# A change to a kernel

A Trainium2 kernel in raw Bass. Each change is traced through the code before it is run; then its result is given, and at the end why.

## The inputs

From the reference program:

~~~python
kernel_name = 'mk_conv_preact_d2_conv_nchw384_r2_e15f68'
~~~

The reference program's inputs, by name, type and shape:

~~~text
x: float32 [16, 192, 32, 32]
L0_conv_in_proj_w: float32 [844, 192]
L0_conv_conv_w: float32 [448, 1, 3, 3]
L0_conv_conv_b: float32 [448]
L0_conv_dt_bias: float32 [12]
L0_conv_A_log: float32 [12]
L0_conv_D: float32 [12]
L0_conv_norm_w: float32 [384]
L0_conv_norm_b: float32 [384]
L0_conv_out_proj_w: float32 [192, 384]
L1_conv_W_proj: float32 [416, 192]
L1_conv_b_proj: float32 [416]
L1_conv_A_log: float32 [192, 16]
L1_conv_D: float32 [192]
L1_conv_dt_bias: float32 [192]
L1_conv_W_out: float32 [192, 192]
L1_conv_b_out: float32 [192]
~~~

## The kernel

This version passes the check below. Parts that the changes do not touch are left out, as marked.

~~~python
from contextlib import ExitStack
import concourse.bass as bass
from concourse import mybir
ALU = mybir.AluOpType
ACT = mybir.ActivationFunctionType
F32 = mybir.dt.float32
BF16 = mybir.dt.bfloat16
AX_X = mybir.AxisListType.X
P = 128
B, C, H, W = 16, 192, 32, 32
L = H * W
Q = 128
NCH = L // Q
CB_ = C - P
GROUP = 6
NG = C // GROUP
GEPS = 1e-5
LEPS = 1e-5
DI = 384
NS = 32
NH = 12
HD = 32
XM = DI // P
CONVD = DI + 2 * NS
PROJ0 = 2 * DI + 2 * NS + NH
ZD = DI + NH
HPB = 4
NRB = NH // HPB
MASKED = -1e30
S1 = 16
PROJ1 = 2 * C + 2 * S1
DG = P // S1
NDG = C // DG
HALF = L // 2
CPH = HALF // Q
UNITS = 2 * NDG
SLOTS = UNITS
# ... lines 38 to 50 stand in the diff
MID = 1
P1_TILES = (("dA", 0), ("xdB", 0), ("xdB", 1), ("xA", 0), ("B", 0), ("C", 0), ("dA", 1), ("xA", 1), ("B", 1), ("C", 1))
EARLY = 6
RING = 4
MID_STORE_AT = 8
YQ = 2
YG = NDG // YQ
class Signal:
    def __init__(self, sem, per_image):
        self.sem, self.per_image = sem, per_image
    def at(self, n, k):
        return n * self.per_image + k
# ... lines 63 to 69 left out
def build(nc, scratch, x_d, inw_d, cw_d, cb_d, dtb_d, alog0_d, d0_d, nw_d, nb_d, outw_d,
          wp_d, bp_d, alog1_d, d1_d, dtb1_d, wo_d, bo_d, out_d):
    with ExitStack() as ctx:
        def sb(name, shape, dt=F32):
            return ctx.enter_context(nc.sbuf_tensor(name, shape, dt))
        def sem(name):
            return ctx.enter_context(nc.semaphore(name))
        def sig(name, per_image):
            return Signal(sem(name), per_image)
# ... lines 79 to 85 stand in the diff
        P1_BANKS = (3, 4, 5, 6, 7, 0, 5, 6, 7, 5)
        ident = sb("ident", [P, P])
        identb = sb("identb", [P, P], BF16)
        upper = sb("upper", [P, P])
        ones = sb("ones", [P, P])
# ... lines 91 to 95 left out
        wt0a = sb("wt0a", [P, PROJ0])
        wt0b = sb("wt0b", [CB_, PROJ0])
        wo0 = sb("wo0", [P, XM, C])
        wt1a = sb("wt1a", [P, WCOLS])
        wt1b = sb("wt1b", [CB_ + 2, WCOLS])
# ... lines 101 to 106 stand in the diff
        aneg0 = sb("aneg0", [P, NH])
        dcol = sb("dcol", [P, XM])
        diagd = sb("diagd", [P, XM, P])
        nwc = sb("nwc", [P, XM])
        nbc = sb("nbc", [P, XM])
        aneg1 = sb("aneg1", [P, NDG])
        d1c = sb("d1c", [P, 2])
        boc = sb("boc", [P, 2])
# ... lines 115 to 126 left out
        cpad = [sb(f"cpad{m}", [P, H + 2, W + 2]) for m in range(XM)]
        bcpad = sb("bcpad", [P, H // 2 + 2, W + 2])
        xs = [sb(f"xs{m}", [P, L]) for m in range(XM)]
        bcacc = sb("bcacc", [P, HALF])
        bs = sb("bs", [NS, L])
        cs_ = sb("cs_", [NS, L])
# ... lines 133 to 143 left out
        xtok = sb("xtok", [P, 2, DI + NS])
        cbt = sb("cbt", [P, 2, Q])
        att = sb("att", [P, 2, NH, Q])
        xw = sb("xw", [P, 2, DI])
        state = sb("state", [NS, DI])
# ... lines 149 to 154 left out
        yzt = sb("yzt", [P, 2, XM, Q])
        x1a = [sb(f"x1a{p}", [P, L]) for p in range(2)]
        x1b = [sb(f"x1b{p}", [CB_, L]) for p in range(2)]
        xcm = [sb(f"xcm{p}", [P, 3, HALF]) for p in range(2)]
        brep = [sb(f"brep{p}", [P, L]) for p in range(2)]
        crep = [sb(f"crep{p}", [P, L]) for p in range(2)]
        delta = sb("delta", [P, 3, HALF])
        u1 = sb("u1", [P, 3, HALF])
        drep = sb("drep", [P, RING, HALF])
        urep = sb("urep", [P, RING, HALF])
        decay = sb("decay", [P, 2, HALF])
        hst = sb("hst", [P, 3, HALF])
# ... lines 167 to 174 stand in the diff
        s_const = sem("constants_made")
        s_pool = sem("pool_constants")
        s_wload = sem("weights_loaded")
        s_wps = sem("weight_transposed")
        s_wev = sem("weight_copied")
        s_prep = sem("weights_prepared")
# ... lines 181 to 189 left out
        fill_copied = sig("fill_copied", FILLS)
        conv_done = sig("conv_done", len(CONV_GROUPS))
        silu_done = sig("silu_done", 2 * XM + 4)
# ... lines 193 to 208 left out
        row_ps = sig("row_ps", NCH * NRB)
        row_exp = sig("row_exp", NCH * NRB)
# ... lines 211 to 228 left out
        p1_copied = sig("p1_copied", 10)
# ... lines 230 to 236 left out
        delta_read = [sig(f"delta_read{k}", 16 * UNITS // RING) for k in range(RING)]
        u_read = [sig(f"u_read{k}", 16 * UNITS // RING) for k in range(RING)]
        w_made = sig("w_made", UNITS)
        decay_ready = sig("decay_ready", UNITS)
        scanned = sig("scanned", UNITS)
        carried = sig("carried", NDG)
        hc_ready = sig("hc_ready", UNITS)
# ... lines 244 to 252 stand in the diff
        dve_mid_steps = sig("dve_mid_steps", DVE_MID_STEPS)
        act_mid_steps = sig("act_mid_steps", ACT_MID_STEPS)
        block = ctx.enter_context(nc.Block())
        def bc(ap, shape):
            return ap.to_broadcast(shape)
        def chunk_at(s, stage):
            c, odd = divmod(s - SSD_AT - stage, 2)
# ... lines 260 to 268 left out
        nat0 = attv[:, 0:7 * C].rearrange("p (r c) -> p r c", c=C)
        nato = attv[:, 7 * C:11 * C].rearrange("p (r c) -> p r c", c=DI)
        natp = attv[:, 11 * C:15 * C].rearrange("p (r c) -> p r c", c=C)
        natw = y0[:, 0, :].rearrange("p (r c) -> p r c", c=C)
        jobs = []
        for r in range(7):
            n = min(P, PROJ0 - r * P)
            parts = [(0, n, r * P if r < 3 else ZD + (r - 3) * P)]
            if r == 6:
                parts = [(0, 2 * NS, ZD + DI), (2 * NS, NH, DI)]
            for c0, kn, dst in ((0, P, wt0a), (P, CB_, wt0b)):
                jobs.append((nat0[0:n, r, c0:c0 + kn], n, kn, [(dst[0:kn, d:d + w], s, w) for s, w, d in parts]))
        for r in range(2):
            n = P if r == 0 else CB_
            for m in range(XM):
                jobs.append((nato[0:n, r, m * P:(m + 1) * P], n, P, [(wo0[:, m, r * P:r * P + n], 0, n)]))
        for r in range(4):
            n = min(P, PROJ1 - r * P)
            for c0, kn, dst in ((0, P, wt1a), (P, CB_, wt1b)):
                outs = [(dst[0:kn, r * P:r * P + n], 0, n)]
                if r == 1:
                    outs = [(dst[0:kn, P:P + CB_], 0, CB_), (dst[0:kn, COL_D:COL_D + CB_], CB_, CB_)]
                if r == 2:
                    outs = [(dst[0:kn, COL_D + CB_:COL_D + P], 0, CB_), (dst[0:kn, COL_DB:COL_DB + CB_], CB_, CB_)]
                if r == 3:
                    outs = [(dst[0:kn, d:d + P].rearrange("p (n d) -> p n d", d=DG), s0, S1) for s0, d in ((0, COL_B), (S1, COL_C))]
# ... lines 295 to 306 left out
        def _(sp):
            n = [0]
            def load(dst, src):
                sp.dma_start(dst, src, allow_slow_non_contiguous=True).then_inc(s_wload, 16)
                n[0] += 1
            def load_x(k):
                sp.dma_start(xa[:, :], x_d[k, 0:P, :]).then_inc(x_loaded.sem, 16)
                sp.dma_start(xb[:, :], x_d[k, P:C, :]).then_inc(x_loaded.sem, 16)
# ... lines 315 to 325 left out
            for h in range(2):
                load(cw[h * 2 * NS:(h + 1) * 2 * NS, XM, :], cw_d[DI:CONVD, :])
                load(cb[h * 2 * NS:(h + 1) * 2 * NS, XM:XM + 1], cb_d[DI:CONVD].rearrange("(p a) -> p a", a=1))
# ... lines 329 to 336 left out
            load(d1c[:, 0:1], d1_d[0:P].rearrange("(p a) -> p a", a=1))
            for h in range(2):
                load(d1c[h * CB_:(h + 1) * CB_, 1:2], d1_d[P:C].rearrange("(p a) -> p a", a=1))
            sp.wait_ge(s_const, 1)
            load(boc[:, 0:1], bo_d[0:P].rearrange("(p a) -> p a", a=1))
            load(boc[0:CB_, 1:2], bo_d[P:C].rearrange("(p a) -> p a", a=1))
            bp = bp_d.rearrange("(a n) -> a n", a=1)
            for d, s0, w in ((0, 0, C), (COL_D, C, P), (COL_DB, C + P, CB_)):
                load(wt1b[CB_:CB_ + 1, d:d + w], bp[:, s0:s0 + w])
            load(bbc[CB_:CB_ + 1, :], bp[:, 2 * C:2 * C + 2 * S1])
# ... lines 347 to 349 left out
            def keep(par, which, src, piece, done):
                if piece == MID:
                    for h in range(2):
                        sp.dma_start(scratch[par, which, P:C, h * HALF:(h + 1) * HALF],
                                     src[h * CB_:(h + 1) * CB_, MID, :]).then_inc(done.sem, 16)
                else:
                    h = piece // 2
                    sp.dma_start(scratch[par, which, 0:P, h * HALF:(h + 1) * HALF], src[:, piece, :]).then_inc(done.sem, 16)
            def read_repeated(b, i, par, prev):
                hf, g = i // NDG, i % NDG
                if i == 0:
                    sp.wait_ge(kept_first.sem, kept_first.at(b, 16 * 6))
                elif i >= RING or prev:
                    sp.wait_ge(scanned.sem, scanned.at(b, i - RING + 1))
                for which, (dst, read) in enumerate(((drep, delta_read), (urep, u_read))):
                    if which == 1 and i == NDG - 1:
                        sp.wait_ge(kept_second.sem, kept_second.at(b, 16 * 2))
                    src = scratch[par, which, g * DG:(g + 1) * DG, hf * HALF:(hf + 1) * HALF]
# ... lines 368 to 375 stand in the diff
                        if s == MID_STORE_AT:
                            sp.wait_ge(delta_ready.sem, delta_ready.at(b, 2))
                            keep(par, 0, delta, 2, kept_second)
                            sp.wait_ge(u1_second.sem, u1_second.at(b, 1))
                            keep(par, 1, u1, 2, kept_second)
                        read_repeated(b, s, par, end)
                    if load_next and s == PRE_AT + RING:
                        sp.wait_ge(x1_ready.sem, x1_ready.at(b + 1, 2 * NCH))
                        load_x(b + 2)
                if first:
                    sp.wait_ge(delta_ready.sem, delta_ready.at(b + 1, 1))
                    for piece in (0, MID):
                        keep(1 - par, 0, delta, piece, kept_first)
                    sp.wait_ge(u1_first.sem, u1_first.at(b + 1, 1))
                    for piece in (0, MID):
# ... lines 391 to 393 left out
            with sp.Fori(0, (B - 4) // 2) as i:
# ... lines 395 to 400 left out
            sp.wait_ge(stored.sem, B * 32)
        @block.gpsimd
        def _(pool):
# ... lines 404 to 409 left out
            nc.gpsimd.memset(boc[:, :], 0.0).then_inc(s_const, 1)
            pool.wait_ge(s_const, 1)
            made_before(nc.gpsimd.memset(xnb[CB_:CB_ + 2, :], 1.0))
            for t in (ident, identb, maskneg):
# ... lines 414 to 436 left out
            pool.wait_ge(s_prep, PREPS)
# ... lines 438 to 440 left out
            def scaled_x(n, c):
# ... lines 442 to 446 left out
                nc.gpsimd.tensor_tensor(xw[:, c % 2, :].rearrange("p (h d) -> p h d", d=HD),
                                        xtok[:, c % 2, 0:DI].rearrange("p (h d) -> p h d", d=HD),
                                        bc(wend[:, c, :].unsqueeze(2), [P, NH, HD]), ALU.mult).then_inc(xw_ready.sem, 1)
            def attention(n, c, h0, h1):
                pool.wait_ge(row_exp.sem, row_exp.at(n, NRB * c + h1 // HPB))
                pool.wait_ge(cbt_copied.sem, cbt_copied.at(n, c + 1))
                a = att[:, c % 2, h0:h1, :]
                nc.gpsimd.tensor_tensor(a, a, bc(cbt[:, c % 2, :].unsqueeze(1), [P, h1 - h0, Q]),
                                        ALU.mult).then_inc(att_ready.sem, 1)
# ... lines 456 to 475 left out
            def second_half(n, s, par):
                if s == 4:
                    pool.wait_ge(delta_ready.sem, delta_ready.at(n, 2))
                    nc.gpsimd.tensor_tensor(u1[:, 2, :], delta[:, 2, :], xcm[par][:, 2, :], ALU.mult).then_inc(u1_second.sem, 1)
            def states_by_c(n, i, par, prev):
                hf = i // NDG
                pool.wait_ge(scanned.sem, scanned.at(n, i + 1))
                if i == 0:
                    pool.wait_ge(p1_copied.sem, p1_copied.at(n, EARLY))
                if i == NDG:
                    pool.wait_ge(p1_copied.sem, p1_copied.at(n, 10))
                if i >= 2 or prev:
                    pool.wait_ge(y_sum_ps.sem, y_sum_ps.at(n, i - 1))
                nc.gpsimd.tensor_tensor(hc[:, i % 2, :], hst[:, i % 3, :], crep[par][:, hf * HALF:(hf + 1) * HALF],
                                        ALU.mult).then_inc(hc_ready.sem, 1)
# ... lines 491 to 503 left out
        def _(act):
            nc.scalar.preload_act_table_set(EXP_LN)
            for j, (_, n, kn, outs) in enumerate(jobs):
                act.wait_ge(s_wps, j + 1)
                for dst, s, w in outs:
# ... lines 509 to 511 left out
                    nc.scalar.copy(dst, src).then_inc(s_wev, 1)
# ... lines 513 to 518 left out
            act.wait_ge(s_prep, PREPS)
            def copy_fill(n, k):
                ps = bank[FILL_BANKS[k % 3]]
                act.wait_ge(fill_ps.sem, fill_ps.at(n, k + 1))
                if k == 6:
                    ins = nc.scalar.copy(dtx[:, :, :].rearrange("p c h -> p (c h)"), ps[:, 0:NCH * NH])
                elif k == 4:
                    ins = nc.scalar.copy(bcpad[:, 1:17, 1:W + 1], ps[:, :].rearrange("p (r w) -> p r w", w=W))
                elif k == 5:
                    nc.scalar.copy(bcpad[0:64, 17, 1:W + 1], ps[0:64, 0:W])
                    ins = nc.scalar.copy(bcpad[64:P, 0, 1:W + 1], ps[64:P, 0:W])
                else:
                    m, h = FILL_TILES[k]
                    ins = nc.scalar.copy(cpad[m][:, 1 + 16 * h:17 + 16 * h, 1:W + 1],
                                         ps[:, :].rearrange("p (r w) -> p r w", w=W))
                ins.then_inc(fill_copied.sem, 1)
            def exp_rows(n, c, r):
                act.wait_ge(row_ps.sem, row_ps.at(n, NRB * c + r + 1))
# ... lines 537 to 540 left out
                for k in range(HPB):
                    h = HPB * r + k
                    ins = nc.scalar.activation(att[:, c % 2, h, :], bank[ROW_BANKS[r]][:, k * Q:(k + 1) * Q], ACT.Exp,
                                               bias=ncs[:, c, h:h + 1])
                ins.then_inc(row_exp.sem, 1)
            def first_block(n, s, step, par, last, again):
                for k, at in enumerate(FILL_AT):
                    if s == at + 1:
                        copy_fill(n, k)
                if s == 10:
# ... lines 551 to 553 left out
                    act.wait_ge(dte_ready.sem, dte_ready.at(n, 1))
                    nc.scalar.activation(dtl[:, :, :], dte[:, :, :], ACT.Ln, bias=1.0).then_inc(dtl_ready.sem, 1)
                if s == 12:
                    act.wait_ge(csum_ready.sem, csum_ready.at(n, 1))
# ... lines 558 to 576 stand in the diff
                    if c >= 2:
                        act.wait_ge(o0_ps.sem, o0_ps.at(n, c - 1))
                    for m in range(XM):
                        ins = nc.scalar.activation(yzt[:, c % 2, m, :], bank[B_CBT][:, (m + 1) * Q:(m + 2) * Q],
                                                   ACT.Identity, bias=nbc[:, m:m + 1], scale=nwc[:, m:m + 1])
# ... lines 582 to 587 left out
                if c >= 0:
# ... lines 589 to 593 left out
                    nc.scalar.copy(xtok[:, c % 2, :], bank[B_XY][:, 0:DI + NS]).then_inc(xt_copied.sem, 1)
                    act.wait_ge(cb_ps.sem, cb_ps.at(n, c + 1))
                    if c >= 2:
                        act.wait_ge(att_ready.sem, att_ready.at(n, 2 * (c - 1)))
                    nc.scalar.copy(cbt[:, c % 2, :], bank[B_CBT][:, 0:Q]).then_inc(cbt_copied.sem, 1)
                for k in range(EARLY):
                    if s == PRE_AT + P1_AT[k] + 1:
# ... lines 601 to 612 stand in the diff
                if what == "xdB":
                    rows_h = slice(h * CB_, (h + 1) * CB_)
                    nc.scalar.copy(xcm[par][rows_h, MID, :], ps[0:CB_, :])
                    nc.scalar.copy(delta[rows_h, MID, :], ps[CB_:P, :]).then_inc(p1_copied.sem, 1)
                else:
                    dst = {"dA": delta[:, PIECE[h], :], "xA": xcm[par][:, PIECE[h], :],
                           "B": brep[par][:, h * HALF:(h + 1) * HALF], "C": crep[par][:, h * HALF:(h + 1) * HALF]}[what]
                    nc.scalar.copy(dst, ps[:, :]).then_inc(p1_copied.sem, 1)
            def softplus_parts(n, h, step):
                cc = slice(0, 2) if h == 0 else slice(2, 3)
                act.wait_ge(p1_copied.sem, p1_copied.at(n, 3 if h == 0 else EARLY + 1))
# ... lines 624 to 627 left out
                nc.scalar.activation(sp_l[:, cc, :], sp_e[:, cc, :], ACT.Ln, bias=1.0).then_inc(spl_ready.sem, 1)
# ... lines 629 to 636 left out
                        copy_projected(n, k, par, False, False)
            def copy_y(n, q, prev):
                hf, k = q // YQ, q % YQ
                act.wait_ge(y_sum_ps.sem, y_sum_ps.at(n, YG * (q + 1)))
                if q == 0 and prev:
# ... lines 642 to 651 stand in the diff
                        first_block(b + 1, s, step, 1 - par, scan, end)
                    if scan:
                        read = delta_read[s % RING]
                        act.wait_ge(read.sem, read.at(b, 16 * (s // RING + 1)))
                        if s >= 2 or end:
                            act.wait_ge(scanned.sem, scanned.at(b, s - 1))
                        g = s % NDG
                        nc.scalar.activation(decay[:, s % 2, :], drep[:, s % RING, :], ACT.Exp,
                                             scale=aneg1[:, g:g + 1]).then_inc(decay_ready.sem, 1)
                        if 2 <= s < NDG + 2:
                            act.wait_ge(scanned.sem, scanned.at(b, s - 1))
                            nc.scalar.copy(carry[:, s - 2:s - 1], hst[:, (s - 2) % 3, HALF - 1:HALF]).then_inc(carried.sem, 1)
                        for q in range(2 * YQ - 1):
                            if s == YG * (q + 1) + 2:
                                copy_y(b, q, end)
# ... lines 667 to 672 stand in the diff
        def _(dve):
            dve.wait_ge(s_const, 2)
            nc.vector.tensor_reduce(sel[:, :], ident[:, :].rearrange("p (n d) -> p d n", d=DG), AX_X, ALU.add).then_inc(s_prep, 1)
            dve.wait_ge(s_wload, 16 * NLOADS)
# ... lines 677 to 682 stand in the diff
            def channel_stats(t, k, n, h):
                return nc.vector.bn_stats(st[0:n, k, h, :], t[:, h * HALF:(h + 1) * HALF])
            def channel_moments():
                nc.vector.memset(spare[:, :], 0.0)
                nc.vector.bn_aggr(mv[:, 0, :], st[:, 0, :, :].rearrange("p a s -> p (a s)")).then_inc(stats_ready.sem, 1)
                nc.vector.bn_aggr(mv[0:CB_, 1, :], st[0:CB_, 1, :, :].rearrange("p a s -> p (a s)")).then_inc(stats_ready.sem, 1)
            def group_deviation(n, g, step):
                dve.wait_ge(gmean_ps.sem, gmean_ps.at(n, g + 1))
                step(nc.vector.tensor_scalar(gm[:, :], bank[3][:, 0:2], 1.0 / GROUP, None, ALU.mult))
                step(nc.vector.tensor_tensor(gd[:, :], mv[:, :, 0], gm[:, :], ALU.subtract))
                step(nc.vector.tensor_tensor(gd[:, :], gd[:, :], gd[:, :], ALU.mult))
                nc.vector.tensor_tensor(gq[:, :], gd[:, :], mv[:, :, 1], ALU.add).then_inc(gdev_ready.sem, 1)
            def group_variance(n, g):
                dve.wait_ge(gvar_ps.sem, gvar_ps.at(n, g + 1))
                nc.vector.tensor_scalar(gv[:, :], bank[4][:, 0:2], 1.0 / GROUP, GEPS, ALU.mult, ALU.add).then_inc(gve_ready.sem, 1)
            def normalise_groups(n, g, ta, tb):
                dve.wait_ge(grstd_ready.sem, grstd_ready.at(n, g + 1))
                nc.vector.tensor_scalar(xna[:, :], ta, gm[:, 0:1], gr[:, 0:1], ALU.subtract, ALU.mult).then_inc(xn_ready.sem, 1)
                nc.vector.tensor_scalar(xnb[0:CB_, :], tb, gm[0:CB_, 1:2], gr[0:CB_, 1:2],
                                        ALU.subtract, ALU.mult).then_inc(xn_ready.sem, 1)
# ... lines 703 to 711 stand in the diff
                if t == 0:
                    ins = nc.vector.tensor_scalar(accv, win, cw[:, m, 0:1], None, ALU.mult)
                else:
                    ins = nc.vector.scalar_tensor_tensor(accv, win, cw[:, m, t:t + 1], accv, ALU.mult, ALU.add)
                if t < 8:
                    step(ins)
                else:
                    ins.then_inc(conv_done.sem, 1)
            def softplus(v, e, l, u, out, step):
                step(nc.vector.tensor_scalar(u, e, 1.0, None, ALU.add))
                step(nc.vector.scalar_tensor_tensor(u, u, -1.0, e, ALU.add, ALU.subtract))
                step(nc.vector.tensor_tensor(u, l, u, ALU.subtract))
                return nc.vector.scalar_tensor_tensor(out, v, 0.0, u, ALU.max, ALU.add)
            def carry_state(n, c, step):
                sv = state[:, :].rearrange("p (h d) -> p h d", d=HD)
                dve.wait_ge(state_ps.sem, state_ps.at(n, c + 1))
                if c == 0:
                    nc.vector.tensor_copy(state[:, :], bank[B_STATE][0:NS, 0:DI]).then_inc(state_ready.sem, 1)
                    return
                step(nc.vector.tensor_tensor(sv, sv, bc(cexp[0:NS, 1, c, :].unsqueeze(2), [NS, NH, HD]), ALU.mult))
                nc.vector.tensor_tensor(state[:, :], state[:, :], bank[B_STATE][0:NS, 0:DI], ALU.add).then_inc(state_ready.sem, 1)
            def from_state(n, c):
                dve.wait_ge(inter_ps.sem, inter_ps.at(n, c))
                nc.vector.tensor_tensor(yint[:, c % 2, :].rearrange("p (h d) -> p h d", d=HD),
                                        bank[B_STATE][:, 0:DI].rearrange("p (h d) -> p h d", d=HD),
                                        bc(cexp[:, 0, c, :].unsqueeze(2), [P, NH, HD]), ALU.mult).then_inc(yint_ready.sem, 1)
            def chunk_output(n, c, step):
# ... lines 739 to 743 left out
                else:
                    dve.wait_ge(yint_ready.sem, yint_ready.at(n, c))
                    ins = nc.vector.tensor_tensor(y0[:, c % 2, :], yint[:, c % 2, :], bank[B_XY][:, 0:DI], ALU.add)
# ... lines 747 to 751 left out
                nc.vector.tensor_scalar(lve[:, c % 2:c % 2 + 1], lmv[:, c % 2, 1:2], LEPS, None, ALU.add).then_inc(lve_ready.sem, 1)
            def normalise(n, c):
                dve.wait_ge(lrs_ready.sem, lrs_ready.at(n, c + 1))
                nc.vector.tensor_scalar(y0[:, c % 2, :], y0[:, c % 2, :], lmv[:, c % 2, 0:1], lrs[:, c % 2:c % 2 + 1],
                                        ALU.subtract, ALU.mult).then_inc(ynorm_ready.sem, 1)
            def gate(n, c):
# ... lines 758 to 760 left out
                nc.vector.tensor_tensor(yz, yz, bank[B_GATE][:, 0:DI], ALU.mult).then_inc(gated.sem, 1)
            def residual(n, c, par):
                dve.wait_ge(o0_ps.sem, o0_ps.at(n, c + 1))
                t = slice(c * Q, (c + 1) * Q)
                nc.vector.tensor_tensor(x1a[par][:, t], bank[B_OUT][:, 0:Q], xa[:, t], ALU.add).then_inc(x1_ready.sem, 1)
                nc.vector.tensor_tensor(x1b[par][:, t], bank[B_OUT][0:CB_, Q:2 * Q], xb[:, t], ALU.add).then_inc(x1_ready.sem, 1)
            def first_block_soon(n, s, step, par, last, again):
# ... lines 768 to 775 left out
                if s == 9:
                    dve.wait_ge(fill_copied.sem, fill_copied.at(n, 7))
                    nc.vector.tensor_tensor(dtx[:, :, :], dtx[:, :, :], bc(dtb[:, :].unsqueeze(1), [P, NCH, NH]),
                                            ALU.add).then_inc(dtx_ready.sem, 1)
                if s == 11:
                    dve.wait_ge(dtl_ready.sem, dtl_ready.at(n, 1))
                    step(softplus(dtx[:, :, :], dte[:, :, :], dtl[:, :, :], dtu[:, :, :], dt0[:, :, :], step))
                    nc.vector.tensor_tensor(da0[:, :, :], dt0[:, :, :], bc(aneg0[:, :].unsqueeze(1), [P, NCH, NH]),
                                            ALU.mult).then_inc(da_ready.sem, 1)
# ... lines 785 to 790 left out
                if s == 13:
# ... lines 792 to 794 left out
                    nc.vector.tensor_tensor(wend[:, :, :], wend[:, :, :], dt0[:, :, :], ALU.mult).then_inc(wend_ready.sem, 1)
# ... lines 796 to 821 left out
            def first_block_later(n, s, step, par, again):
# ... lines 823 to 829 left out
                if 0 <= s - CONV_AT < len(TAPS):
                    for k in range(sum(TAPS[:s - CONV_AT]), sum(TAPS[:s - CONV_AT + 1])):
                        conv_tap(n, k, step)
                c = chunk_at(s, SSD_LAST)
                if c in (CPH - 1, NCH - 1):
                    h = c // CPH
                    dve.wait_ge(x1_ready.sem, x1_ready.at(n, 2 * (c + 1)))
                    channel_stats(x1a[par], 0, P, h)
                    ins = channel_stats(x1b[par], 1, CB_, h)
# ... lines 839 to 843 left out
                if s == PRE_AT + 8:
                    dve.wait_ge(delta_ready.sem, delta_ready.at(n, 1))
                    dve.wait_ge(p1_copied.sem, p1_copied.at(n, 4))
                    nc.vector.tensor_tensor(u1[:, 0:2, :], delta[:, 0:2, :], xcm[par][:, 0:2, :], ALU.mult).then_inc(u1_first.sem, 1)
            def softplus_piece(n, h, step):
                cc = slice(0, 2) if h == 0 else slice(2, 3)
# ... lines 850 to 852 left out
            def inputs(b, i, par):
                hf = i // NDG
                if i == 0:
                    dve.wait_ge(p1_copied.sem, p1_copied.at(b, EARLY))
                if i == NDG:
                    dve.wait_ge(p1_copied.sem, p1_copied.at(b, 10))
                read = u_read[i % RING]
                dve.wait_ge(read.sem, read.at(b, 16 * (i // RING + 1)))
                w = urep[:, i % RING, :]
                nc.vector.tensor_tensor(w, w, brep[par][:, hf * HALF:(hf + 1) * HALF], ALU.mult).then_inc(w_made.sem, 1)
            def scan_unit(n, i, prev):
# ... lines 864 to 867 left out
                    dve.wait_ge(hc_ready.sem, hc_ready.at(n, i - 2))
                    if 3 <= i < NDG + 3:
                        dve.wait_ge(carried.sem, carried.at(n, i - 2))
                if hf:
# ... lines 872 to 899 stand in the diff
                        if end:
                            scan_unit(b - 1, UNITS - 1, False)
                    elif scan:
                        scan_unit(b, s - 1, end)
                    if scan:
# ... lines 905 to 914 stand in the diff
            passes(dve, run)
        @block.tensor
        def _(pe):
            pe.wait_ge(s_const, 2)
            pe.wait_ge(s_wload, 16 * NLOADS)
            for j, (src, n, kn, outs) in enumerate(jobs):
                if j >= 8:
                    pe.wait_ge(s_wev, copies[j - 8])
                nc.tensor.transpose(bank[j % 8][0:kn, 0:n], src, ident[0:n, 0:n]).then_inc(s_wps, 1)
            pe.wait_ge(s_prep, PREPS)
            pe.wait_ge(s_wev, copies[-1] + 2)
            def mm(out, lhsT, rhs, start, stop):
                return nc.tensor.matmul(out, lhsT, rhs, start=start, stop=stop, skip_group_check=True)
            def group_sum(out, stats):
                for m in range(2):
                    mm(out[:, m:m + 1], ga[:, m * P:(m + 1) * P], stats[0], True, False)
                    ins = mm(out[:, m:m + 1], gb[:, m * P:(m + 1) * P], stats[1], False, True)
# ... lines 932 to 938 left out
            def fill(n, k):
# ... lines 940 to 942 left out
                if k >= 3:
                    pe.wait_ge(fill_copied.sem, fill_copied.at(n, k - 2))
                if k == 6:
                    for c in range(NCH):
                        t = slice(c * Q, (c + 1) * Q)
                        o = ps[:, c * NH:(c + 1) * NH]
                        mm(o, xna[:, t], wt0a[:, DI:ZD], True, False)
                        ins = mm(o, xnb[0:CB_, t], wt0b[:, DI:ZD], False, True)
                elif k in (4, 5):
                    w0 = ZD + DI
                    for h, (t0, w) in enumerate(((0, HALF), (HALF, HALF)) if k == 4 else ((HALF, W), (HALF - W, W))):
                        o = ps[64 * h:64 * (h + 1), 0:w]
                        mm(o, wt0a[:, w0:w0 + 2 * NS], xna[:, t0:t0 + w], True, False)
# ... lines 956 to 963 left out
            def rows(n, c, r):
# ... lines 965 to 969 left out
                mm(ps[:, :].rearrange("p (h q) -> p h q", q=Q), identb[:, :],
                   bc(maskneg[:, :].unsqueeze(1), [P, HPB, Q]), False, True).then_inc(row_ps.sem, 1)
            def transposed_x(n, c):
                t = slice(c * Q, (c + 1) * Q)
                if c == CPH:
                    pe.wait_ge(silu_done.sem, silu_done.at(n, 2 * XM + 4))
# ... lines 976 to 979 left out
                nc.tensor.transpose(bank[B_XY][:, DI:DI + NS], bs[:, t], ident[0:NS, 0:NS]).then_inc(xt_ps.sem, 1)
            def b_by_c(n, c):
# ... lines 982 to 986 left out
                mm(bank[B_CBT][:, 0:Q], bs[:, t], cs_[:, t], True, True).then_inc(cb_ps.sem, 1)
            def own_state(n, c):
# ... lines 989 to 991 left out
                mm(bank[B_STATE][0:NS, 0:DI], xtok[:, c % 2, DI:DI + NS], xw[:, c % 2, :], True, True).then_inc(state_ps.sem, 1)
            def from_state(n, c):
                pe.wait_ge(state_ready.sem, state_ready.at(n, c))
                mm(bank[B_STATE][:, 0:DI], cs_[:, c * Q:(c + 1) * Q], state[:, :], True, True).then_inc(inter_ps.sem, 1)
# ... lines 996 to 1036 left out
            def first_block(n, s, again):
                if s == 1:
                    if again is not None:
                        pe.wait_ge(p1_copied.sem, p1_copied.at(n - 1, EARLY))
# ... lines 1041 to 1043 left out
                for k, at in enumerate(FILL_AT):
                    if s == at:
                        if k == 0 and again is not None:
                            pe.wait_ge(p1_copied.sem, p1_copied.at(n - 1, 10))
                        fill(n, k)
                if s == 11:
                    pe.wait_ge(da_ready.sem, da_ready.at(n, 1))
                    pe.wait_ge(fill_copied.sem, fill_copied.at(n, FILLS))
                    w = NCH * NH
                    mm(bank[B_CSUM][:, 0:w], upper[:, :], da0[:, :, :].rearrange("p c h -> p (c h)"), True, True)
                    mm(bank[B_CSUM][:, w:2 * w], ones[:, :], da0[:, :, :].rearrange("p c h -> p (c h)"), True, True).then_inc(cs_ps.sem, 1)
                c = chunk_at(s, 0)
                if c >= 0:
                    if c == 0:
                        pe.wait_ge(silu_done.sem, silu_done.at(n, XM + 4))
                        pe.wait_ge(csum_ready.sem, csum_ready.at(n, 1))
                    b_by_c(n, c)
                    if c >= 1:
                        pe.wait_ge(row_exp.sem, row_exp.at(n, NRB * c - 1))
# ... lines 1063 to 1068 left out
                if c >= 0:
                    if c >= 1:
                        from_state(n, c)
                    pe.wait_ge(row_exp.sem, row_exp.at(n, NRB * c + 1))
# ... lines 1073 to 1076 left out
                if c >= 0:
                    if c >= 1:
                        pe.wait_ge(row_exp.sem, row_exp.at(n, NRB * c))
                    rows(n, c, 2)
                if s == PRE_AT + 1:
                    group_means(n, 1)
                if s == PRE_AT + 2:
                    group_variances(n, 1)
                for k in range(EARLY):
                    if s == PRE_AT + P1_AT[k]:
                        if k == 0:
                            pe.wait_ge(xn_ready.sem, xn_ready.at(n, 4))
                        project(n, k)
            def project(n, k):
                what, h = P1_TILES[k]
                o = bank[P1_BANKS[k]]
                c0 = {"xA": 0, "xdB": P, "dA": COL_D, "B": COL_B, "C": COL_C}[what]
                t = slice(h * HALF, (h + 1) * HALF)
                mm(o[:, :], wt1a[:, c0:c0 + P], xna[:, t], True, False)
                mm(o[:, :], wt1b[:, c0:c0 + P], xnb[:, t], False, True).then_inc(p1_ps.sem, 1)
            def second_half(n, s):
                if s == 0:
                    pe.wait_ge(p1_copied.sem, p1_copied.at(n, EARLY))
# ... lines 1100 to 1103 left out
                if s == 2:
                    pe.wait_ge(p1_copied.sem, p1_copied.at(n, EARLY + 1))
                    project(n, EARLY + 3)
            def sum_states(n, i, prev):
                g = i % YG
                if g == 0:
                    q = i // YG
                    if q:
                        pe.wait_ge(y1_copied.sem, y1_copied.at(n, q))
                    elif prev:
                        pe.wait_ge(y1_copied.sem, y1_copied.at(n - 1, 2 * YQ))
                pe.wait_ge(hc_ready.sem, hc_ready.at(n, i + 1))
                for c in range(CPH):
# ... lines 1117 to 1150 stand in the diff
                        first_block(b + 1, s, end if scan else None)
# ... lines 1152 to 1164 stand in the diff
        ("L0_conv_D", (NH,)), ("L0_conv_norm_w", (DI,)), ("L0_conv_norm_b", (DI,)),
        ("L0_conv_out_proj_w", (C, DI)), ("L1_conv_W_proj", (PROJ1, C)), ("L1_conv_b_proj", (PROJ1,)),
        ("L1_conv_A_log", (C, S1)), ("L1_conv_D", (C,)), ("L1_conv_dt_bias", (C,)),
        ("L1_conv_W_out", (C, C)), ("L1_conv_b_out", (C,))]
def kernel(**inputs):
# ... lines 1170 to 1179 left out
    args.append(nc.dram_tensor("out_0_dram", (B, C, L), _mybir.dt.float32, kind="ExternalOutput").ap())
    scratch = nc.dram_tensor("scratch", (2, 2, C, L), _mybir.dt.float32, kind="Internal").ap()
    build(nc, scratch, *args)
    r = _run(nc, [arrays], core_ids=[0])
    return r.results[0]["out_0_dram"].reshape(B, C, H, W)
~~~

## The check

Each version is built for the chip and then run in the instruction-level simulator with its race detector on. The run must end, and the outputs must be finite and agree with the reference within bounds. A version can fail by a data race, a semaphore race, a deadlock, NaN or inf, wrong values, a read of memory that it has not written, or a refusal by the build. The simulator fills memory that was never written with NaN and refuses most reads of bytes that still belong to an earlier tile.

## Change 1, to the kernel above

~~~diff
--- before.py
+++ after.py
@@ -38,13 +38,13 @@
 FILLS = 9
 FILL_AT = (4, 4, 5, 5, 6, 6, 7, 9, 9)
 CONV_AT = 6
-TAPS = (5, 5, 5, 5, 5, 5, 5, 3, 6, 3, 3, 3, 3, 3, 3, 1)
+TAPS = (6, 6, 6, 6, 6, 6, 5, 5, 4, 3, 3, 3, 4)
 CONV_GROUPS = ((0, 0), (1, 0), (3, 0), (2, 0), (0, 1), (1, 1), (2, 1))
-SSD_AT = 15
+SSD_AT = 14
 SSD_LAST = 9
 PRE_AT = SSD_AT + 2 * (NCH - 1) + SSD_LAST
 P1_AT = (4, 4, 5, 5, 6, 7)
-TAIL_AT = 6
+END_AT = (31, 4)
 COL_DB, COL_D, COL_B, COL_C = C, 2 * P, 2 * C, 2 * C + P
 WCOLS = 2 * C + 2 * P
 PIECE = (0, 2)
@@ -79,7 +79,7 @@
         bank = [ctx.enter_context(nc.psum_tensor(f"bank{i}", [P, 512], F32)) for i in range(8)]
         B_GATE, B_OUT, B_YSUM = 0, 1, 2
         B_XY, B_CBT, B_STATE = 3, 4, 5
-        B_YT = 0
+        B_YT, B_LAST = 6, 7
         FILL_BANKS = (3, 4, 5)
         B_CSUM = 3
         ROW_BANKS = (6, 6, 7)
@@ -101,6 +101,8 @@
         bbc = sb("bbc", [CB_ + 1, 2 * S1])
         wo1a = sb("wo1a", [P, C])
         wo1b = sb("wo1b", [P, C])
+        wod1a = sb("wod1a", [P, C])
+        wod1b = sb("wod1b", [P, C])
         cw = sb("cw", [P, XM + 1, 9])
         cb = sb("cb", [P, XM + 1])
         dtb = sb("dtb", [P, NH])
@@ -167,8 +169,8 @@
         carry = sb("carry", [P, NDG])
         hc = sb("hc", [P, 2, HALF])
         y1 = sb("y1", [P, NCH, C])
-        y1ta = sb("y1ta", [P, 2, Q])
-        y1tb = sb("y1tb", [P, 2, Q])
+        y1ta = xw[:, 0, 0:2 * Q].rearrange("p (k q) -> p k q", q=Q)
+        y1tb = xw[:, 1, 0:2 * Q].rearrange("p (k q) -> p k q", q=Q)
         attv = att[:, :, :, :].rearrange("p a h q -> p (a h q)")
         sp_e = attv[:, 0:3 * HALF].rearrange("p (c d) -> p c d", d=HALF)
         sp_l = attv[:, 3 * HALF:6 * HALF].rearrange("p (c d) -> p c d", d=HALF)
@@ -244,9 +246,10 @@
         y_sum_ps = sig("y_sum_ps", UNITS)
         y1_copied = sig("y1_copied", 2 * YQ)
         y1t_ps = sig("y1t_ps", NCH)
-        y1t_made = sig("y1t_made", NCH)
+        y1t_copied = sig("y1t_copied", NCH)
+        x1_ps = sig("x1_ps", NCH)
         o1_ps = sig("o1_ps", NCH)
-        out_ready = sig("out_ready", 2 * NCH)
+        out_ready = sig("out_ready", NCH)
         stored = sig("stored", 32)
         dve_steps = sig("dve_steps", DVE_STEPS)
         act_steps = sig("act_steps", ACT_STEPS)
@@ -368,8 +371,8 @@
                     sp.dma_start(dst[:, i % RING, :], bc(src.unsqueeze(0), [S1, DG, HALF])).then_inc(read[i % RING].sem, 16)
             def traffic(b, par, scan, end, first, load_next):
                 for s in range(SLOTS):
-                    if end and s == TAIL_AT + NCH + RING:
-                        sp.wait_ge(out_ready.sem, out_ready.at(b - 1, 2 * NCH))
+                    if end and s == END_AT[1] + CPH + RING + 1:
+                        sp.wait_ge(out_ready.sem, out_ready.at(b - 1, NCH))
                         sp.dma_start(out_d[b - 1, 0:P, :], x1a[1 - par][:, :]).then_inc(stored.sem, 16)
                         sp.dma_start(out_d[b - 1, P:C, :], x1b[1 - par][:, :]).then_inc(stored.sem, 16)
                     if scan:
@@ -558,19 +561,6 @@
                     nc.scalar.activation(lndt[:, :, :], lndt[:, :, :], ACT.Ln).then_inc(lndt_ready.sem, 1)
                     nc.scalar.activation(cexp[:, :, :, :], csum[:, :, :, :], ACT.Exp).then_inc(cexp_ready.sem, 1)
                     nc.scalar.activation(wend[:, :, :], wend[:, :, :], ACT.Exp).then_inc(wexp_ready.sem, 1)
-                if s in SILU_AT:
-                    half = SILU_AT.index(s)
-                    act.wait_ge(conv_done.sem, conv_done.at(n, (4, 7)[half]))
-                    for m in range(XM):
-                        v = xs[m][:, half * HALF:(half + 1) * HALF]
-                        nc.scalar.activation(v, v, ACT.Silu, bias=cb[:, m:m + 1]).then_inc(silu_done.sem, 1)
-                    if half == 0:
-                        for h in range(2):
-                            for k, dst in enumerate((bs, cs_)):
-                                r = 64 * h + NS * k
-                                nc.scalar.activation(dst[:, h * HALF:(h + 1) * HALF], bcacc[r:r + NS, :], ACT.Silu,
-                                                     bias=cb[r:r + NS, XM:XM + 1]).then_inc(silu_done.sem, 1)
-                    nc.scalar.preload_act_table_set(EXP_LN)
                 c = chunk_at(s, 6)
                 if c >= 0:
                     act.wait_ge(yt_ps.sem, yt_ps.at(n, c + 1))
@@ -601,12 +591,26 @@
                         copy_projected(n, k, par, last, again)
                 if s == PRE_AT + 6:
                     softplus_parts(n, 0, step)
+            def silu(n, s):
+                if s in SILU_AT:
+                    half = SILU_AT.index(s)
+                    act.wait_ge(conv_done.sem, conv_done.at(n, (4, 7)[half]))
+                    for m in range(XM):
+                        v = xs[m][:, half * HALF:(half + 1) * HALF]
+                        nc.scalar.activation(v, v, ACT.Silu, bias=cb[:, m:m + 1]).then_inc(silu_done.sem, 1)
+                    if half == 0:
+                        for h in range(2):
+                            for k, dst in enumerate((bs, cs_)):
+                                r = 64 * h + NS * k
+                                nc.scalar.activation(dst[:, h * HALF:(h + 1) * HALF], bcacc[r:r + NS, :], ACT.Silu,
+                                                     bias=cb[r:r + NS, XM:XM + 1]).then_inc(silu_done.sem, 1)
+                    nc.scalar.preload_act_table_set(EXP_LN)
             def copy_projected(n, k, par, last, again):
                 act.wait_ge(p1_ps.sem, p1_ps.at(n, k + 1))
                 if k == 0 and last:
                     act.wait_ge(kept_second.sem, kept_second.at(n - 1, 16 * 2))
                 if k == 0 and again:
-                    act.wait_ge(y1t_made.sem, y1t_made.at(n - 2, NCH))
+                    act.wait_ge(y1t_copied.sem, y1t_copied.at(n - 2, NCH))
                     act.wait_ge(hc_ready.sem, hc_ready.at(n - 2, UNITS))
                 what, h = P1_TILES[k]
                 ps = bank[P1_BANKS[k]]
@@ -642,10 +646,27 @@
                     act.wait_ge(y1t_ps.sem, y1t_ps.at(n - 1, NCH))
                 nc.scalar.copy(y1[:, CPH * hf:CPH * (hf + 1), k * YG * DG:(k + 1) * YG * DG],
                                bank[B_YSUM][:, 0:CPH * YG * DG].rearrange("p (c d) -> p c d", d=YG * DG)).then_inc(y1_copied.sem, 1)
+            def finish(n, s, h, par):
+                j = s - END_AT[h]
+                r = slice(h * CB_, (h + 1) * CB_)
+                if 0 <= j < CPH:
+                    k = CPH * h + j
+                    act.wait_ge(y1t_ps.sem, y1t_ps.at(n, k + 1))
+                    if k >= 2:
+                        act.wait_ge(o1_ps.sem, o1_ps.at(n, k - 1))
+                    nc.scalar.copy(y1ta[:, k % 2, :], bank[B_YT][:, 0:Q])
+                    nc.scalar.copy(y1tb[r, k % 2, :], bank[B_YT][r, Q:2 * Q]).then_inc(y1t_copied.sem, 1)
+                if 1 <= j <= CPH:
+                    k = CPH * h + j - 1
+                    act.wait_ge(o1_ps.sem, o1_ps.at(n, k + 1))
+                    t = slice(k * Q, (k + 1) * Q)
+                    nc.scalar.activation(x1a[par][:, t], bank[B_LAST][:, 0:Q], ACT.Identity, bias=boc[:, 0:1])
+                    nc.scalar.activation(x1b[par][:, t], bank[B_LAST][0:CB_, Q:2 * Q], ACT.Identity,
+                                         bias=boc[0:CB_, 1:2]).then_inc(out_ready.sem, 1)
             def run(b, par, scan, end, first):
                 step = Steps(act, act_steps, b + 1)
                 mid_step = Steps(act, act_mid_steps, b)
-                for s in range(SLOTS if scan or first else TAIL_AT + NCH + 1):
+                for s in range(SLOTS if scan or first else END_AT[1] + CPH + 1):
                     if scan:
                         second_half(b, s, par, mid_step)
                     if first:
@@ -667,6 +688,11 @@
                     if end:
                         if s == 2:
                             copy_y(b - 1, 2 * YQ - 1, False)
+                        finish(b - 1, s, 1, 1 - par)
+                    if scan:
+                        finish(b, s, 0, par)
+                    if first:
+                        silu(b + 1, s)
                 assert not first or step.done == ACT_STEPS, step.done
             passes(act, run)
         @block.vector
@@ -677,6 +703,8 @@
             for m in range(XM):
                 nc.vector.tensor_scalar(diagd[:, m, :], ident[:, :], dcol[:, m:m + 1], None, ALU.mult).then_inc(s_prep, 1)
             dve.wait_ge(s_wev, copies[-1] + 4)
+            nc.vector.tensor_scalar(wod1a[:, :], wo1a[:, :], d1c[:, 0:1], None, ALU.mult).then_inc(s_prep, 1)
+            nc.vector.tensor_scalar(wod1b[:, :], wo1b[:, :], d1c[:, 1:2], None, ALU.mult).then_inc(s_prep, 1)
             nc.vector.tensor_scalar(aneg0[:, :], aneg0[:, :], -1.0, None, ALU.mult).then_inc(s_prep, 1)
             nc.vector.tensor_scalar(aneg1[:, :], aneg1[:, :], -1.0, None, ALU.mult).then_inc(s_prep, 1)
             dve.wait_ge(s_prep, PREPS)
@@ -703,9 +731,9 @@
             def conv_tap(n, k, step):
                 o, t = k // 9, k % 9
                 m, h = CONV_GROUPS[o]
+                if t == 0 and h == 0:
+                    dve.wait_ge(fill_copied.sem, fill_copied.at(n, (2, 4, 9, 6)[m]))
                 image, acc = (cpad[m], xs[m][:, h * HALF:(h + 1) * HALF]) if m < XM else (bcpad, bcacc[:, :])
-                if t == 0:
-                    dve.wait_ge(fill_copied.sem, fill_copied.at(n, (2, 4, 6, 9)[min(o, 3)]))
                 r0 = h * H // 2 + t // 3
                 accv = acc.rearrange("p (r w) -> p r w", w=W)
                 win = image[:, r0:r0 + H // 2, t % 3:t % 3 + W]
@@ -872,28 +900,10 @@
                     dve.wait_ge(carried.sem, carried.at(n, g + 1))
                 nc.vector.tensor_tensor_scan(hst[:, i % 3, :], decay[:, i % 2, :], urep[:, i % RING, :],
                                              carry[:, g:g + 1] if hf else 0.0, ALU.mult, ALU.add).then_inc(scanned.sem, 1)
-            def with_skip(n, k, par):
-                h = k // CPH
-                t = slice((k % CPH) * Q, (k % CPH + 1) * Q)
-                r = slice(h * CB_, (h + 1) * CB_)
-                dve.wait_ge(y1t_ps.sem, y1t_ps.at(n, k + 1))
-                if k >= 2:
-                    dve.wait_ge(o1_ps.sem, o1_ps.at(n, k - 1))
-                nc.vector.scalar_tensor_tensor(y1ta[:, k % 2, :], xcm[par][:, PIECE[h], t], d1c[:, 0:1],
-                                               bank[B_YT][:, 0:Q], ALU.mult, ALU.add)
-                nc.vector.scalar_tensor_tensor(y1tb[r, k % 2, :], xcm[par][r, MID, t], d1c[r, 1:2],
-                                               bank[B_YT][r, Q:2 * Q], ALU.mult, ALU.add).then_inc(y1t_made.sem, 1)
-            def finish(n, k, par):
-                dve.wait_ge(o1_ps.sem, o1_ps.at(n, k + 1))
-                t = slice(k * Q, (k + 1) * Q)
-                nc.vector.scalar_tensor_tensor(x1a[par][:, t], bank[B_OUT][:, 0:Q], boc[:, 0:1], x1a[par][:, t],
-                                               ALU.add, ALU.add).then_inc(out_ready.sem, 1)
-                nc.vector.scalar_tensor_tensor(x1b[par][:, t], bank[B_OUT][0:CB_, Q:2 * Q], boc[0:CB_, 1:2], x1b[par][:, t],
-                                               ALU.add, ALU.add).then_inc(out_ready.sem, 1)
             def run(b, par, scan, end, first):
                 step = Steps(dve, dve_steps, b + 1)
                 mid_step = Steps(dve, dve_mid_steps, b)
-                for s in range(SLOTS if scan or first else TAIL_AT + NCH + 1):
+                for s in range(SLOTS if scan or first else END_AT[1] + CPH + 1):
                     if first:
                         first_block_soon(b + 1, s, step, 1 - par, scan, end)
                     if s == 0:
@@ -905,10 +915,6 @@
                         inputs(b, s, par)
                         if s == 3:
                             softplus_piece(b, 1, mid_step)
-                    if end and 0 <= s - TAIL_AT < NCH:
-                        with_skip(b - 1, s - TAIL_AT, 1 - par)
-                    if end and 0 <= s - TAIL_AT - 1 < NCH:
-                        finish(b - 1, s - TAIL_AT - 1, 1 - par)
                     if first:
                         first_block_later(b + 1, s, step, 1 - par, end)
                 assert not first or step.done == DVE_STEPS, step.done
@@ -1117,34 +1123,48 @@
                     o = c * YG * DG + g * DG
                     ins = mm(bank[B_YSUM][:, o:o + DG], hc[:, i % 2, c * Q:(c + 1) * Q], sel[:, :], True, True)
                 ins.then_inc(y_sum_ps.sem, 1)
+            def finish(n, s, h, par):
+                j = s - END_AT[h]
+                r = slice(h * CB_, (h + 1) * CB_)
+                if 0 <= j < CPH:
+                    k = CPH * h + j
+                    if j == 0:
+                        pe.wait_ge(y1_copied.sem, y1_copied.at(n, YQ * (h + 1)))
+                    if k >= 1:
+                        pe.wait_ge(y1t_copied.sem, y1t_copied.at(n, k))
+                    nc.tensor.transpose(bank[B_YT][:, 0:P], y1[:, k, 0:P], ident[:, :])
+                    mm(bank[B_YT][r, Q:2 * Q], y1[:, k, P:C], ident[:, :], True, True).then_inc(y1t_ps.sem, 1)
+                if 1 <= j <= CPH:
+                    k = CPH * h + j - 1
+                    pe.wait_ge(y1t_copied.sem, y1t_copied.at(n, k + 1))
+                    if k >= 1:
+                        pe.wait_ge(out_ready.sem, out_ready.at(n, k))
+                    t = slice((j - 1) * Q, j * Q)
+                    tt = slice(k * Q, (k + 1) * Q)
+                    tiles = [(bank[B_LAST][0:w, m * Q:(m + 1) * Q], slice(m * P, m * P + w)) for m, w in enumerate((P, CB_))]
+                    for (o, c), x1 in zip(tiles, (x1a, x1b)):
+                        w = c.stop - c.start
+                        ins = mm(o, ident[0:w, 0:w], x1[par][:, tt], w == P, False)
+                    ins.then_inc(x1_ps.sem, 1)
+                    for o, c in tiles:
+                        mm(o, wod1a[:, c], xcm[par][:, PIECE[h], t], False, False)
+                        mm(o, wo1a[:, c], y1ta[:, k % 2, :], False, False)
+                    pe.wait_ge(x1_ps.sem, x1_ps.at(n, k + 1))
+                    for o, c in tiles:
+                        mm(o, wod1b[r, c], xcm[par][r, MID, t], False, False)
+                        ins = mm(o, wo1b[r, c], y1tb[r, k % 2, :], False, True)
+                    ins.then_inc(o1_ps.sem, 1)
             def run(b, par, scan, end, first):
-                for s in range(SLOTS if scan or first else TAIL_AT + NCH + 1):
+                for s in range(SLOTS if scan or first else END_AT[1] + CPH + 1):
                     if s < 3:
                         if end:
                             sum_states(b - 1, UNITS - 3 + s, False)
                     elif scan:
                         sum_states(b, s - 3, end)
                     if end:
-                        k = s - TAIL_AT
-                        if k == 0:
-                            pe.wait_ge(y1_copied.sem, y1_copied.at(b - 1, 2 * YQ))
-                        if 0 <= k < NCH:
-                            h = k // CPH
-                            if k >= 1:
-                                pe.wait_ge(y1t_made.sem, y1t_made.at(b - 1, k))
-                            nc.tensor.transpose(bank[B_YT][:, 0:P], y1[:, k, 0:P], ident[:, :])
-                            mm(bank[B_YT][h * CB_:(h + 1) * CB_, Q:2 * Q], y1[:, k, P:C], ident[:, :], True, True).then_inc(y1t_ps.sem, 1)
-                        if 1 <= k <= NCH:
-                            h = (k - 1) // CPH
-                            pe.wait_ge(y1t_made.sem, y1t_made.at(b - 1, k))
-                            if k >= 2:
-                                pe.wait_ge(out_ready.sem, out_ready.at(b - 1, 2 * (k - 1)))
-                            for m, w in enumerate((P, CB_)):
-                                o = bank[B_OUT][0:w, m * Q:(m + 1) * Q]
-                                mm(o, wo1a[:, m * P:m * P + w], y1ta[:, (k - 1) % 2, :], True, False)
-                                ins = mm(o, wo1b[h * CB_:(h + 1) * CB_, m * P:m * P + w],
-                                         y1tb[h * CB_:(h + 1) * CB_, (k - 1) % 2, :], False, True)
-                            ins.then_inc(o1_ps.sem, 1)
+                        finish(b - 1, s, 1, 1 - par)
+                    if scan:
+                        finish(b, s, 0, par)
                     if scan:
                         second_half(b, s)
                     if first:
@@ -1152,13 +1172,13 @@
             passes(pe, run)
 EXP_LN = "natural_log_exp_and_others"
 NLOADS = 57
-PREPS = 6
+PREPS = 8
 DVE_STEPS = 95
 ACT_STEPS = 2
 DVE_MID_STEPS = 3
 ACT_MID_STEPS = 1
 FILL_TILES = {0: (0, 0), 1: (0, 1), 2: (1, 0), 3: (1, 1), 7: (2, 0), 8: (2, 1)}
-SILU_AT = (14, 22)
+SILU_AT = (12, 19)
 TINY = 1.1754944e-38
 _INS = [("x", (B, C, L)), ("L0_conv_in_proj_w", (PROJ0, C)), ("L0_conv_conv_w", (CONVD, 9)),
         ("L0_conv_conv_b", (CONVD,)), ("L0_conv_dt_bias", (NH,)), ("L0_conv_A_log", (NH,)),
~~~

### Trace

1. Hunks in order.
- Constants: `TAPS` becomes 13 entries, `SSD_AT` 15 to 14, `TAIL_AT` becomes `END_AT = (31, 4)`.
- Banks: `B_YT` 0 to 6, and new `B_LAST` 7.
- SBUF: new `wod1a`/`wod1b`; `y1ta`/`y1tb` become views of `xw`.
- Semaphores: `y1t_made` becomes `y1t_copied`, `x1_ps` is new, `out_ready` falls to 8 per image.
- SP: the store slot and its count change.
- ACT: silu moves to the end of a slot. The `again` wait is renamed. `finish` now copies y1t and evacuates the result.
- DVE: two weight preparations are added, the `conv_tap` wait moves, and `with_skip`/`finish` are removed.
- PE: `finish` folds the skip and residual into matmuls and runs in two halves.
- Tail: `PREPS` 6 to 8, `SILU_AT` (12, 19).

2. Sizes: `NDG` = 24, `SLOTS` = 48, `YG` = 12, `CPH` = 4, `NCH` = 8, `PRE_AT` = 14+14+9 = 37. Early projections fall in slots 41 to 44, within 48. `TAPS` sums to 36+10+4+9+4 = 63 = 7·9. SBUF gains 1536 bytes and loses 2048 per partition.

3. Does any conv wait move wrongly? The lookup `(2, 4, 9, 6)[m]` fires for h == 0, so the groups in order m = 0, 1, 3, 2 get 2, 4, 6, 9, as before; the h = 1 groups reuse images already waited for. Tap 27 (m = 2) is reached in DVE slot 10. Fills 7 and 8 are issued in PE slot 9 and copied at the head of ACT slot 10, which needs nothing from the later part of DVE slot 10.

4. Silu: six slots of six taps give 36 taps, four groups, by slot 11; `SILU_AT[0]` = 12 waits for 4. All 63 taps finish in slot 18; slot 19 waits for 7. Chunk 0 starts in slot 14 with `silu_done` XM+4, chunk 4 in slot 22 with 2·XM+4. `preload_act_table_set(EXP_LN)` follows silu, so the next slot's Exp has its set. No cycle.

5. Weights. `s_prep`: sel 1, diagd 3, wod 2, aneg 2 = 8 = `PREPS`. Both new operations stand after the `s_wload` wait that covers `d1c` and the `copies[-1] + 4` wait that precedes the existing negations. The copies into `wo1a`/`wo1b` are in left-out lines; PE's old wait on `copies[-1] + 2` is no larger. PE waits `s_prep` 8 before any use.

6. Algebra: W·(y + D·x) equals W·y + (W·D)·x. `wod1a` scales by `d1c[:, 0:1]` over channels 0–127, and `wod1b` by column 1, loaded in both 64-row halves. The identity matmuls add x1, and ACT adds `boc`. The old three terms are all there.

7. PSUM bits in bank 7. Tile 0 runs with `start = w == P` True over 128 partitions, clearing the whole bank in all four quadrants. Tile 1 has start False into columns 128–255, where the bits are clear, so it overwrites; the rest accumulate. The Trainium skill's PSUM page describes this idiom: only the first matmul in the bank uses the clearing flag, and groups use disjoint columns. Later k repeats the clear after `out_ready` k.

8. Row tiles: the x1b matmul uses K = 64 in rows 0–63. For h = 1 the `wod1b[r]` matmuls use rows 64–127 in the same bank, and different row tiles must not meet there. `pe.wait_ge(x1_ps.sem, x1_ps.at(n, k + 1))` stands between, so they do not overlap. The next k waits for `out_ready`.

9. Handshake, k = 0 in slot 31: PE transposes; ACT waits `y1t_ps` 1, copies, raises `y1t_copied` 1. Slot 32: PE waits 1, transposes k = 1, then the final matmuls for k = 0 raise `o1_ps` 1; ACT evacuates and raises `out_ready` 1. Slot 33: PE k = 1 waits `out_ready` 1. In h = 1, slot 4 has k = 4 and waits `y1t_copied` 4; slot 8 finishes k = 7. The short loop is range(9), so slot 8 is included. SP waits 8 in slot 13, without needing later work. No deadlock.

10. Removed waits: `copy_projected` guarded `xcm` through `y1t_made`, when DVE was the last reader. PE now reads `xcm` after `y1t_copied`. ACT itself waited `o1_ps` 8 in slot 8 before its slot-42 overwrite, so this closes. `y1` is guarded by `copy_y`'s `y1t_ps` wait.

11. The `xw` alias. Next image: Pool's `scaled_x` for chunk 0 reads `xtok`, which ACT writes in slot 14 or later, after ACT's slot-8 `o1_ps` 8; its wait is left out, but the data needs it. In slot 31, ACT overwrites after `y1t_ps` 1. `from_state` for chunk 7 needs the state of chunk 6, so `own_state(6)` has already read `xw`. Whether a chunk-7 `scaled_x` exists is left out.

12. Bank 7 against rows and projections. PE's first write, in slot 32, waits `y1t_copied` 1, raised at the end of ACT slot 31 after that slot's `first_block`. Projection 4 in slot 43 follows `sum_states` 40, whose `hc_ready` rests on the ACT decay of slot 40, after the slot-35 evacuation. In the next pass, bank 7 is written in slot 5 after `y1t_copied` 5, from ACT slot 4. Closed so far as ACT's copies are within those slots.

13. Bank 6 in slot 31: could ACT still read rows (7, 1)? PE's explicit wait is only `y1_copied` 2, raised in ACT slot 26. `sum_states` 28 comes first and waits `hc_ready` 29. That comes from Pool, whose `attention` waits `row_exp`; if Pool's chunk-7 attention for the bank-6 rows precedes that hc, the order holds. With the lags decay i, scan i+1, sum i+3, hc lands naturally around slot 30, but Pool's loop is left out. Nothing printed shows a collision or fully closes one.

14. Bank 6 in slot 4: projection 7 was made about slots 0–1. PE waits `y1_copied` 4, raised at the end of ACT slot 2 after that slot's `second_half`. The copy slot for k = 7 is left out; a copy by slot 2 closes it.

15. `x1a` lifetime: PE reads chunk k, ACT overwrites it after `o1_ps` k+1, and SP stores after `out_ready` 8. The next residual starts beyond slot 14; its wait on `stored` is unprinted and unchanged.

16. Weighing: counts, accumulation bits, row tiles and the alias close. The riskiest access is the slot-31 transpose into bank 6, ordered apparently through `pe.wait_ge(hc_ready.sem, hc_ready.at(n, i + 1))` and Pool's unprinted order. A bank conflict there is the chief possible failure. The forecast is a pass.

Verdict before the run: it passes the check (chance of passing: 66 in 100).

### Result

The version failed with a data race.

~~~text
PsumBankConflict: PSUM bank conflict (core 0): PE WRITE(bank6) and the earlier Activation READ(bank6) both use PSUM bank 6, partitions 0-31, and nothing orders them: the earlier instruction is Activation instruction #434 and engine PE is only synchronized with Activation instructions through #426.
Prior Instruction I-3507 : ACT Activation out=[dt.float32@att_set+2432:[[3072, 128], [1, 128]]] in=[dt.float32@bank6_set+384:[[512, 128], [1, 128]], dt.float32@ncs_set+91:[[96, 128], [1, 1]], 1, 0] func=ActivationFunctionType.Exp  update:S[row_exp]++1
Current Instruction I-10887 :  PE Matmult wait:S[y1_copied]>=2 out=[dt.float32@bank6_set:[[512, 128], [1, 128]]] in=[dt.float32@ident_set:[[128, 128], [1, 128]], dt.float32@y1_set:[[1536, 128], [1, 128]]] start_tensor_calc=True stop_tensor_calc=True is_transpose=True tile_size=(128, 128) tile_position=(0, 0) 
~~~

## Trying a fix

Step 13 of the trace found this fault: PE's slot-31 transpose writes bank6 behind `y1_copied>=2` only. Activation instruction #434 reads `bank6_set+384` with bias `ncs_set+91`, which is row (7, 1), head 7, of image n + 1; PE is synchronized only through #426.

~~~diff
--- before.py
+++ after.py
@@ -1124,5 +1124,5 @@
                     ins = mm(bank[B_YSUM][:, o:o + DG], hc[:, i % 2, c * Q:(c + 1) * Q], sel[:, :], True, True)
                 ins.then_inc(y_sum_ps.sem, 1)
-            def finish(n, s, h, par):
+            def finish(n, s, h, par, following):
                 j = s - END_AT[h]
                 r = slice(h * CB_, (h + 1) * CB_)
@@ -1131,4 +1131,8 @@
                     if j == 0:
                         pe.wait_ge(y1_copied.sem, y1_copied.at(n, YQ * (h + 1)))
+                    if following and h == 0 and j < 2:
+                        pe.wait_ge(row_exp.sem, row_exp.at(n + 1, NRB * NCH - 1 + j))
+                    if following and h == 1 and j == 0:
+                        pe.wait_ge(p1_copied.sem, p1_copied.at(n + 1, EARLY + 2))
                     if k >= 1:
                         pe.wait_ge(y1t_copied.sem, y1t_copied.at(n, k))
@@ -1163,7 +1167,7 @@
                         sum_states(b, s - 3, end)
                     if end:
-                        finish(b - 1, s, 1, 1 - par)
+                        finish(b - 1, s, 1, 1 - par, scan)
                     if scan:
-                        finish(b, s, 0, par)
+                        finish(b, s, 0, par, first)
                     if scan:
                         second_half(b, s)
~~~

Count 23 of `row_exp` for image n + 1 puts row (7, 1) before the bank 6 transpose, and 24 in slot 32 covers row (7, 2) before bank 7. Count 8 of `p1_copied` covers projection 7 before slot 4. The flag drops the waits where no following image exists. The new risk is a deadlock if a left-out line issues the last rows later than slot 31; another hidden race is also possible. A pass is likelier. Chance of passing: 80 in 100.

The patched version passed the check.

The run confirms that the added waits remove the conflict without a deadlock; the patched version was not run on a chip. Count 23 is the cure. Counts 24 and 8 guard pairs whose timing rests on left-out lines, and no run tested them alone. PE gives up running ahead of those ACT reads. "`y1_copied>=2` only" is false: PE had also passed `row_exp` 22. Count 23 needs row (7, 1) issued by slot 30, not 31.

## Why change 1 failed

The rule comes from the Trainium skill's PSUM page: accesses by two engines to one bank and quadrant must be ordered.

Before the change `B_YT` was bank 0, away from `ROW_BANKS`. Within an image, each chunk's last read of bank 6 was guarded by the next chunk's `row_exp.at(n, NRB * c - 1)`; chunk 7 has no successor, so PE stood at 22 where 23 was needed.

On a chip, the skill page says an overlap raises `PSUM_COLLISION` and corrupts the read; a transpose landing earlier replaces unread scores. Whether the timing meets it is not run.

The trace in hindsight. Step 13 found the right bank, slot and reader, then left the pair open: "Nothing printed shows a collision or fully closes one." It passed over the row waits and leaned on `hc_ready` landing "naturally around slot 30", which is slot spacing and not an order. Counting PE's printed `row_exp` waits for c = 7 would have given 20, 21 and 22, one short. Step 16 then called the order through Pool apparent and forecast a pass from an open step; the message shows that no such order reached #434.

Step 14 has the same form: it closes if tile 7 is copied out of bank 6 by slot 2, and it leaves that open. The printed `p1_copied.at(n - 1, 10)` wait stands in `first_block`, after `finish` in the slot. The patched version adds `p1_copied.at(n + 1, EARLY + 2)` before the slot-4 transpose; whether that pair would have raced was not run.

To carry over. When a PSUM role moves to a bank used by a pipelined loop, check the last iteration's final reader against the semaphore values that the new writer has actually waited for, directly or through a chain of waits on other engines. A guard held by the next iteration does not exist after the last one.
